# A change to a kernel

A Trainium2 kernel in raw Bass. Each change is traced through the code before it is run; then its result is given, and at the end why.

## The inputs

From the reference program:

~~~python
kernel_name = 'mk_seq_preln_d1_jaxref_r8_f4f777'
_drawn_inputs = setup_inputs
def setup_inputs(seed: int=0):
    np.random.seed(seed)
    _w = jnp.asarray
    def _L0_attn_setup():
        import jax, jax.numpy as jnp
        import numpy as np
        import math
        D = 128
        H = 16
        HEAD_D = D // H
        T = 256
        B = 4
        key = jax.random.key(seed)
        k1, k2, k3 = jax.random.split(key, 3)
        x = jax.random.normal(k1, (B, T, D), dtype=jnp.float32)
        w_attn = jax.random.normal(k2, (D, D + 2 * HEAD_D), dtype=jnp.float32) * (1.0 / math.sqrt(D))
        w_proj = jax.random.normal(k3, (D, D), dtype=jnp.float32) * (1.0 / math.sqrt(D))
        return {'x': x, 'w_attn': w_attn, 'w_proj': w_proj}
    _L0_attn_in = _L0_attn_setup()
    def _L0_ffn_setup():
        import jax, jax.numpy as jnp
        import numpy as np
        DIM = 128
        HEADS = 8
        NUM_EXPERTS = 8192
        NUM_KEYS = 32
        DIM_KEY = 64
        TOPK = 16
        def _rmsnorm(v, g):
            scale = jnp.sqrt(jnp.asarray(v.shape[-1], v.dtype))
            n = jnp.maximum(jnp.linalg.norm(v, axis=-1, keepdims=True), 1e-12)
            return v / n * g * scale
        key = jax.random.key(seed)
        ks = jax.random.split(key, 6)
        B, N = (2, 64)
        x = jax.random.normal(ks[0], (B, N, DIM), dtype=jnp.float32)
        gamma = jnp.ones((DIM,), dtype=jnp.float32)
        wq = jax.random.normal(ks[1], (2 * HEADS * DIM_KEY, DIM), dtype=jnp.float32) * 0.02
        keys = jax.random.normal(ks[2], (HEADS, NUM_KEYS, 2, DIM_KEY), dtype=jnp.float32) * 0.02
        table_down = jax.random.normal(ks[3], (NUM_EXPERTS, DIM), dtype=jnp.float32) * 0.02
        table_up = jax.random.normal(ks[4], (NUM_EXPERTS, DIM), dtype=jnp.float32) * 0.02
        return {'x': x, 'gamma': gamma, 'wq': wq, 'keys': keys, 'table_down': table_down, 'table_up': table_up}
    _L0_ffn_in = _L0_ffn_setup()
    _d = {'L0_attn_x': _L0_attn_in['x'], 'L0_attn_w_attn': _L0_attn_in['w_attn'], 'L0_attn_w_proj': _L0_attn_in['w_proj'], 'L0_ffn_gamma': _L0_ffn_in['gamma'], 'L0_ffn_wq': _L0_ffn_in['wq'], 'L0_ffn_keys': _L0_ffn_in['keys'], 'L0_ffn_table_down': _L0_ffn_in['table_down'], 'L0_ffn_table_up': _L0_ffn_in['table_up']}
    _x0 = _d['L0_attn_x']
    _d['L0_attn_x'] = jax.random.normal(jax.random.fold_in(jax.random.key(seed), 1), (16, 256, 128), dtype=_x0.dtype)
    del _x0
    return _d
def setup_inputs(seed=0):
    import zlib
    import numpy as np
    out = dict(_drawn_inputs(seed))
    spreads = {'L0_ffn_gamma': (1.0, 0.6)}
    factors = {'L0_ffn_wq': 8.0, 'L0_ffn_keys': 8.0, 'L0_ffn_table_down': 8.0, 'L0_ffn_table_up': 8.0}
    for name, (base, spread) in spreads.items():
        noise = np.random.default_rng([zlib.crc32(name.encode()), seed]).standard_normal(out[name].shape)
        drawn = base * np.exp(spread * noise) if base else spread * noise
        out[name] = jnp.asarray(drawn.astype(out[name].dtype))
    for name, factor in factors.items():
        out[name] = (out[name] * factor).astype(out[name].dtype)
    return out
~~~

## The kernel

This version passes the check below. Parts that the changes do not touch are left out, as marked.

~~~python
import concourse.bass as bass
from concourse import mybir
from contextlib import ExitStack
FP32 = mybir.dt.float32
BF16 = mybir.dt.bfloat16
FP16 = mybir.dt.float16
ALU = mybir.AluOpType
ACT = mybir.ActivationFunctionType
AX = mybir.AxisListType
P = 128
BATCHES, T, D = 16, 256, 128
TILES = T // P
H, HD = 16, 8
FH, KEYS, DK = 8, 32, 64
EXPERTS = KEYS * KEYS
CH = EXPERTS // P
TOPK = 16
LISTS = 2 * FH
LN_EPS = 1e-5
MASKED = -float(2 ** 100)
LOWEST = -3.0e38
SIM_PEAK = float(2 ** 15)
Q_PIECE = (0, 0, 0, 1, 1, 2)
K_PIECE = (0, 1, 2, 0, 1, 0)
STACK = len(Q_PIECE) * HD
PAIR_BLOCKS = ((0, 1, 16), (1, 1, 8), (2, 2, 5), (4, 4, 3), (8, 8, 1))
PAIRS = sum(na * nb for _, na, nb in PAIR_BLOCKS)
BANK = 512
MAX_STEPS = 12
def later(batch):
    return not isinstance(batch, int) or batch > 0
def held(eng, value):
    return value if isinstance(value, int) else eng.to_reg(value)
def build(nc, x, w_attn, w_proj, gamma, wq, keys, down, up, consts, out):
    ctx = ExitStack()
    with ctx:
        def sb(name, shape, dt=FP32):
            return ctx.enter_context(nc.sbuf_tensor(name, shape, dt))
        raised = {}
        def signal(name, per_batch=1):
            sem = ctx.enter_context(nc.semaphore(name))
            raised[sem] = per_batch
            return sem
        def at(sem, batch, n):
            return batch * raised[sem] + n
        def every(sem, batch):
            return at(sem, batch, raised[sem])
        q_scratch = nc.dram_tensor("q_scratch", (P, 3, T), BF16, kind="Internal").ap()
        SEL = P + 2 * BANK + T
# ... lines 50 to 62 left out
        wu = sb("wu", [P, CH, D])
        xin = sb("xin", [P, TILES, D])
        stat1 = sb("stat1", [P, TILES, 6])
        mv1 = sb("mv1", [P, TILES, 2])
        rstd1 = sb("rstd1", [P, TILES])
        half_neg = sb("half_neg", [P, TILES])
        ln_tmp = sb("ln_tmp", [P, TILES])
        xhat = sb("xhat", [P, TILES, D])
        xhat_t = sb("xhat_t", [P, T])
        qk_piece = sb("qk_piece", [P, 3, 2 * T], BF16)
# ... lines 73 to 109 left out
        size = sb("size", [P, TILES, FH])
        cut = sb("cut", [P, TILES, FH])
        shifted = sb("shifted", [P, TILES, FH, TOPK])
        exps = sb("exps", [P, TILES, FH, TOPK])
        total = sb("total", [P, TILES, FH])
        log_total = sb("log_total", [P, TILES, FH])
        neg_lse = sb("neg_lse", [P, TILES, FH])
        cut_arg = sb("cut_arg", [P, TILES, FH])
        cut_prob = sb("cut_prob", [P, TILES, FH])
        prob = sb("prob", [P, TILES * FH, EXPERTS])
        acc = sb("acc", [P, TILES, EXPERTS])
        act_t = sb("act_t", [P, CH, T])
        gated_t = sb("gated_t", [P, CH, T])
        fin = sb("fin", [P, TILES, D])
        consts_f, wqs, keyt, wkey_sq, all_ones = [
            prob[:, :, :].rearrange("p a b -> p (a b)")[0:rows, end - width:end] for rows, width, end in (
                (P, SEL + EXPERTS, SEL + EXPERTS), (DK, LISTS * D, 6 * EXPERTS), (DK, LISTS * KEYS, 13 * BANK),
                (P, LISTS * KEYS, 14 * BANK), (P, P, 15 * BANK))]
        score = [ctx.enter_context(nc.psum_tensor(f"score{n}", [P, EXPERTS], FP32)) for n in range(2)]
        att = [ctx.enter_context(nc.psum_tensor(f"att{n}", [P, BANK], FP32)) for n in range(2)]
        misc = [ctx.enter_context(nc.psum_tensor(f"misc{n}", [P, BANK], FP32)) for n in range(2)]
        weights_in = signal("weights_in")
        wa_in = signal("wa_in")
        ident_in = signal("ident_in")
        consts_in = signal("consts_in")
        ones_in = signal("ones_in")
        setup_pool = signal("setup_pool", 5)
        setup_dve = signal("setup_dve")
        wkey_made = signal("wkey_made")
        wkey_read = signal("wkey_read")
        setup_done = signal("setup_done", 2)
        x_in = signal("x_in", 16)
        ln1_step = signal("ln1_step", 5)
        rstd1_made = signal("rstd1_made")
        xhat_made = signal("xhat_made", 2)
        xhat_tp = signal("xhat_tp")
        xhat_t_made = signal("xhat_t_made")
        qk_made = signal("qk_made")
        v_made = signal("v_made")
        qk_high = signal("qk_high")
        qk_rest_made = signal("qk_rest_made")
        qk_middle = signal("qk_middle")
        qk_low = signal("qk_low")
        v_next_made = signal("v_next_made")
        scratch_in = signal("scratch_in", 16)
        stack_in = signal("stack_in", 16 * 2 * len(Q_PIECE))
        max_scores = signal("max_scores", MAX_STEPS)
        max_kept = signal("max_kept", MAX_STEPS)
        max_step = signal("max_step", 6)
        max_tp = signal("max_tp")
        max_t_made = signal("max_t_made")
        max_row_in = signal("max_row_in", 16)
        att_scores = signal("att_scores", MAX_STEPS)
        att_probs = signal("att_probs", MAX_STEPS)
        v_copied = signal("v_copied")
        av_made = signal("av_made")
        y_inverse = signal("y_inverse")
        y_t_made = signal("y_t_made")
        proj_made = signal("proj_made")
        xres_in = signal("xres_in", 16)
        x2_made = signal("x2_made")
        ln2_step = signal("ln2_step", 6)
        scale2_made = signal("scale2_made")
        xn_made = signal("xn_made", 2)
        xn_tp = signal("xn_tp")
        xn_t_made = signal("xn_t_made")
        sim_made = signal("sim_made", 2)
        sim_kept = signal("sim_kept", 2)
        unit_step = signal("unit_step", 6)
# ... lines 179 to 185 left out
        SELECT = 3 * LISTS + len(PAIR_BLOCKS) + 1 + 3 * FH + 1
# ... lines 187 to 206 left out
        def schedule(eng, prologue, iteration):
            prologue()
            iteration(0, d=False, f=True, a=True, p=True)
            with eng.Fori(1, BATCHES - 2) as i:
                iteration(i, d=True, f=True, a=True, p=True)
            iteration(BATCHES - 2, d=True, f=True, a=True, p=False)
            iteration(BATCHES - 1, d=True, f=True, a=False, p=False)
            iteration(BATCHES, d=True, f=False, a=False, p=False)
        @block.sync
        def _(eng):
            x_v = x.rearrange("b (j p) d -> b p j d", p=P)
            out_v = out.rearrange("b (j p) d -> b p j d", p=P)
            def load_x(b):
                value = held(eng, at(xhat_made, b, 0))
                if later(b):
                    eng.wait_ge(setup_dve, 1)
                    eng.wait_ge(xhat_made, value)
                eng.dma_start(xin[:, :, :], x_v[b]).then_inc(x_in, 16)
            def load_residual(b):
                value = held(eng, at(x2_made, b, 0))
                if later(b):
                    eng.wait_ge(setup_dve, 1)
                    eng.wait_ge(x2_made, value)
                eng.dma_start(xres[:, :, :], x_v[b]).then_inc(xres_in, 16)
# ... lines 231 to 250 left out
            def place_max_row(b):
                value = held(eng, every(max_t_made, b))
                used = held(eng, at(att_scores, b, 0))
                eng.wait_ge(max_t_made, value)
                if later(b):
                    eng.wait_ge(att_scores, used)
                row = q_stack[STACK:STACK + 1, :, :].rearrange("o h (j t) -> o (h j) t", t=P)
                eng.dma_start(row, max_t[:, :]).then_inc(max_row_in, 16)
            def store(b):
                value = held(eng, every(fin_made, b))
                eng.wait_ge(setup_dve, 1)
                eng.wait_ge(fin_made, value)
                eng.dma_start(out_v[b], fin[:, :, :]).then_inc(out_stored, 16)
            def prologue():
                load_x(0)
                eng.dma_start(ident[:, :], consts[:, 0:P]).then_inc(ident_in, 16)
                eng.dma_start(wa[:, :], w_attn).then_inc(wa_in, 16)
                eng.dma_start(consts_f, consts).then_inc(consts_in, 16)
                load_x(1)
                for dst, src in ((wp[:, :], w_proj), (gam[:, :], gamma), (wqs[:, :], wq.rearrange("k l d -> k (l d)")),
                                 (keyt[:, :], keys), (wdt[:, :], down),
                                 (wu[:, :, :], up.rearrange("(c p) d -> p c d", p=P))):
                    eng.dma_start(dst, src).then_inc(weights_in, 16)
                eng.wait_ge(setup_dve, 3)
                eng.dma_start(k_stack[STACK:STACK + 1, :], ones_row).then_inc(ones_in, 16)
                stack_pieces(0)
                load_residual(0)
                place_max_row(0)
                stack_pieces(1)
            def iteration(i, d, f, a, p):
                if p:
                    load_x(i + 2)
                if a:
                    load_residual(i + 1)
                    place_max_row(i + 1)
                if d:
                    store(i - 1)
                if p:
                    stack_pieces(i + 2)
            schedule(eng, prologue, iteration)
            eng.wait_ge(out_stored, every(out_stored, BATCHES - 1))
        @block.gpsimd
        def _(eng):
            def rstd(b):
                eng.wait_ge(ln1_step, every(ln1_step, b))
                if later(b):
                    eng.wait_ge(xhat_made, at(xhat_made, b, 0))
                eng.tensor_tensor(rstd1[:, :], ln_tmp[:, :], half_neg[:, :], ALU.pow).then_inc(rstd1_made, 1)
            def qk_low_piece(b):
                eng.wait_ge(qk_middle, every(qk_middle, b))
                if later(b):
                    eng.wait_ge(stack_in, at(stack_in, b, 0))
                    eng.wait_ge(scratch_in, at(scratch_in, b, 0))
                eng.tensor_tensor(qk_piece[:, 2, :], qk_rest[:, :], qk_piece[:, 1, :],
                                  ALU.subtract).then_inc(qk_low, 1)
            def scale(b):
                eng.wait_ge(ln2_step, every(ln2_step, b))
                if later(b):
                    eng.wait_ge(xn_made, at(xn_made, b, 0))
                eng.tensor_tensor(scale2[:, :], bounded[:, :], half_neg[:, :], ALU.pow).then_inc(scale2_made, 1)
            def sim_low_piece(b, j):
                eng.wait_ge(sim_high, at(sim_high, b, j + 1))
                if later(b):
                    eng.wait_ge(piece_tp, at(piece_tp, b, 0))
                v = sim[:, j, :].rearrange("p (h k) -> p h k", h=FH)
                eng.tensor_tensor(pieces[:, j, :, 1, :], v, pieces[:, j, :, 0, :],
                                  ALU.subtract).then_inc(sim_low, 1)
            def add_head(b, j, h):
                eng.wait_ge(prob_masked, at(prob_masked, b, j * FH + h + 1))
                if h == 1:
                    if later(b):
                        eng.wait_ge(acc_tp, at(acc_tp, b, 0))
                    so_far = prob[:, j * FH, :]
                else:
                    eng.wait_ge(acc_added, at(acc_added, b, j * (FH - 1) + h - 1))
                    so_far = acc[:, j, :]
                eng.tensor_tensor(acc[:, j, :], so_far, prob[:, j * FH + h, :], ALU.add).then_inc(acc_added, 1)
            def prologue():
                eng.memset(half_neg[:, :], -0.5).then_inc(setup_pool, 1)
                eng.memset(v_blocks[:, :, :], 0.0).then_inc(setup_pool, 1)
                eng.memset(one_blocks[:, :], 0.0).then_inc(setup_pool, 1)
                eng.memset(all_ones[:, :], 1.0).then_inc(setup_pool, 1)
                eng.wait_ge(setup_pool, 4)
                eng.memset(one_blocks[:, :].rearrange("p (m w) -> p m w", m=4)[:, :, 0:HD],
                           1.0).then_inc(setup_pool, 1)
                rstd(0)
                rstd(1)
                qk_low_piece(0)
                eng.wait_ge(unit_step, 3)
                eng.tensor_tensor(unit_inv[:, :], unit[:, :], half_neg[:, 0:1], ALU.pow).then_inc(unit_step, 1)
                qk_low_piece(1)
                scale(0)
                sim_low_piece(0, 0)
                sim_low_piece(0, 1)
            def iteration(i, d, f, a, p):
                if p:
                    rstd(i + 2)
                if f:
                    add_head(i, 0, 1)
                if p:
                    qk_low_piece(i + 2)
                if f:
                    for h in range(2, 6):
                        add_head(i, 0, h)
                if a:
                    scale(i + 1)
                if f:
                    add_head(i, 0, 6)
                    add_head(i, 0, 7)
                if f and a:
                    for h in range(1, 5):
                        add_head(i, 1, h)
                if a:
                    sim_low_piece(i + 1, 0)
                    sim_low_piece(i + 1, 1)
                if f and a:
                    for h in range(5, FH):
                        add_head(i, 1, h)
            schedule(eng, prologue, iteration)
        @block.scalar
        def _(eng):
            def xhat_back(b):
                eng.wait_ge(xhat_tp, every(xhat_tp, b))
                if later(b):
                    eng.wait_ge(v_made, at(v_made, b, 0))
                eng.activation(xhat_t[:, :], misc[0][:, 0:T], ACT.Copy).then_inc(xhat_t_made, 1)
            def qk_high_piece(b):
                eng.wait_ge(qk_made, every(qk_made, b))
                if later(b):
                    eng.wait_ge(stack_in, at(stack_in, b, 0))
                    eng.wait_ge(scratch_in, at(scratch_in, b, 0))
                eng.activation(qk_piece[:, 0, :], misc[1][:, :], ACT.Copy).then_inc(qk_high, 1)
            def qk_middle_piece(b):
                eng.wait_ge(qk_rest_made, every(qk_rest_made, b))
                eng.activation(qk_piece[:, 1, :], qk_rest[:, :], ACT.Copy).then_inc(qk_middle, 1)
            def v_back(b):
                eng.wait_ge(v_made, every(v_made, b))
                if later(b):
                    eng.wait_ge(v_copied, at(v_copied, b, 0))
                eng.activation(v_next[:, :, :], misc[0][:, 0:TILES * HD].rearrange("p (j e) -> p j e", e=HD),
                               ACT.Copy).then_inc(v_next_made, 1)
            def copy_v(b):
                if later(b):
                    eng.wait_ge(av_made, at(av_made, b, 0))
                else:
                    eng.wait_ge(setup_pool, 5)
                eng.wait_ge(v_next_made, every(v_next_made, b))
                eng.activation(v_blocks[:, :, :].rearrange("p j (m w) -> p j m w", m=4)[:, :, :, 0:HD],
                               v_next[:, :, :].unsqueeze(2).broadcast_to([P, TILES, 4, HD]),
                               ACT.Copy).then_inc(v_copied, 1)
            def max_scores_back(b, u):
# ... lines 402 to 404 left out
                if u < 4:
                    dst = halves[0][:, 4 * u:4 * u + 4, 0, :]
                    src = att[u % 2][:, :].rearrange("p (h k) -> p h k", h=4)
                else:
                    dst = late_scores[:, 2 * (u - 4):2 * (u - 3), :].rearrange("p h k -> p (h k)")
                    src = att[u % 2][:, :]
                eng.activation(dst, src, ACT.Copy).then_inc(max_kept, 1)
            def max_back(b):
                eng.wait_ge(max_tp, every(max_tp, b))
                if later(b):
                    eng.wait_ge(max_row_in, at(max_row_in, b, 0))
                eng.activation(max_t[:, :], misc[0][0:H * TILES, 0:P], ACT.Copy).then_inc(max_t_made, 1)
            def att_exp(b, u):
                if u == 0 and later(b):
                    eng.wait_ge(av_made, at(av_made, b, 0))
                eng.wait_ge(att_scores, at(att_scores, b, u + 1))
                if u < 8:
                    dst = probs0[:, 2 * u:2 * u + 2, :].rearrange("p h t -> p (h t)")
                else:
                    dst = probs1[:, 4 * (u - 8):4 * (u - 7), :].rearrange("p h t -> p (h t)")
                eng.activation(dst, att[u % 2][:, :], ACT.Exp, scale=float(HD) ** -0.5).then_inc(att_probs, 1)
            def copy_x2(b):
                eng.wait_ge(x2_made, every(x2_made, b))
                if later(b):
                    eng.wait_ge(fin_made, at(fin_made, b, 0))
                eng.activation(x2_kept[:, :, :], x2[:, :, :], ACT.Copy).then_inc(x2_copied, 1)
            def xn_back(b):
                eng.wait_ge(xn_tp, every(xn_tp, b))
                if later(b):
                    eng.wait_ge(hidden, at(hidden, b, 0))
                    eng.wait_ge(sim_made, at(sim_made, b, 0))
                eng.activation(xn_t[:, :], misc[0][:, 0:T], ACT.Copy).then_inc(xn_t_made, 1)
            def sim_back(b, j):
                eng.wait_ge(sim_made, at(sim_made, b, j + 1))
                if later(b):
                    eng.wait_ge(select_step, at(select_step, b, 0))
                    eng.wait_ge(sim_low, at(sim_low, b, 0))
                eng.activation(sim[:, j, :], misc[1 - j][:, :], ACT.Copy).then_inc(sim_kept, 1)
            def sim_high_piece(b, j):
                eng.wait_ge(sim_kept, at(sim_kept, b, j + 1))
                if later(b):
                    eng.wait_ge(piece_tp, at(piece_tp, b, 0))
                v = sim[:, j, :].rearrange("p (h k) -> p h k", h=FH)
                eng.activation(pieces[:, j, :, 0, :], v, ACT.Copy).then_inc(sim_high, 1)
            def pieces_back(b, j):
                eng.wait_ge(piece_tp, at(piece_tp, b, j + 1))
                if later(b):
                    eng.wait_ge(scores_made, at(scores_made, b, 0))
                eng.activation(pieces_t[:, j, :, :].rearrange("p h t -> p (h t)"),
                               misc[j][:, :].bitcast(FP16), ACT.Copy).then_inc(piece_t_made, 1)
            def activate(b, n):
                eng.wait_ge(hidden, at(hidden, b, n + 1))
                if later(b):
                    eng.wait_ge(gated, at(gated, b, 0))
                eng.activation(act_t[:, 4 * n:4 * n + 4, :].rearrange("p c t -> p (c t)"),
                               score[n][:, :], ACT.Gelu).then_inc(act_made, 1)
            def best_exp(b, j):
                eng.wait_ge(shifted_made, at(shifted_made, b, j + 1))
                if not later(b):
                    eng.wait_ge(unit_step, 6)
                eng.activation(exps[:, j, :, :].rearrange("p h k -> p (h k)"),
                               shifted[:, j, :, :].rearrange("p h k -> p (h k)"), ACT.Exp,
                               scale=unit[:, :]).then_inc(exps_made, 1)
            def log_sum(b, j):
                eng.wait_ge(total_made, at(total_made, b, j + 1))
                eng.activation(log_total[:, j, :], total[:, j, :], ACT.Ln).then_inc(log_made, 1)
            def threshold(b, j):
                eng.wait_ge(cut_arg_made, at(cut_arg_made, b, j + 1))
                eng.activation(cut_prob[:, j, :], cut_arg[:, j, :], ACT.Exp).then_inc(cut_prob_made, 1)
# ... lines 474 to 483 left out
            def prologue():
                xhat_back(0)
                qk_high_piece(0)
                v_back(0)
                copy_v(0)
                qk_middle_piece(0)
                xhat_back(1)
                for u in range(MAX_STEPS):
                    max_scores_back(0, u)
                max_back(0)
                for u in range(MAX_STEPS):
                    att_exp(0, u)
                qk_high_piece(1)
                v_back(1)
                qk_middle_piece(1)
                xn_back(0)
                sim_back(0, 0)
                sim_back(0, 1)
                sim_high_piece(0, 0)
                sim_high_piece(0, 1)
# ... lines 504 to 555 left out
                    threshold(i, 1)
                    for h in range(3):
                        pair_probs(i, 1, h)
                if a:
                    xn_back(i + 1)
                if f:
                    pair_probs(i, 1, 3)
                    pair_probs(i, 1, 4)
                if a:
                    sim_back(i + 1, 0)
                if f:
                    for h in range(5, FH):
                        pair_probs(i, 1, h)
                if a:
                    sim_back(i + 1, 1)
                    sim_high_piece(i + 1, 0)
                    sim_high_piece(i + 1, 1)
            schedule(eng, prologue, iteration)
        @block.vector
        def _(eng):
            def ln1(b):
                eng.wait_ge(x_in, every(x_in, b))
                for j in range(TILES):
                    eng.bn_stats(stat1[:, j, :], xin[:, j, :]).then_inc(ln1_step, 1)
                value = held(eng, at(ln1_step, b, TILES))
                if later(b):
                    eng.wait_ge(setup_dve, 1)
                eng.wait_ge(ln1_step, value)
                for j in range(TILES):
                    eng.bn_aggr(mv1[:, j, :], stat1[:, j, :]).then_inc(ln1_step, 1)
                eng.wait_ge(ln1_step, at(ln1_step, b, 2 * TILES))
                if later(b):
                    eng.wait_ge(rstd1_made, at(rstd1_made, b, 0))
                eng.tensor_scalar(ln_tmp[:, :], mv1[:, :, 1], LN_EPS, None, ALU.add).then_inc(ln1_step, 1)
            def make_xhat(b):
                eng.wait_ge(rstd1_made, every(rstd1_made, b))
                eng.wait_ge(ln1_step, every(ln1_step, b))
                if later(b):
                    eng.wait_ge(xhat_tp, at(xhat_tp, b, 0))
                for j in range(TILES):
                    eng.tensor_scalar(xhat[:, j, :], xin[:, j, :], mv1[:, j, 0:1], rstd1[:, j:j + 1],
                                      ALU.subtract, ALU.mult).then_inc(xhat_made, 1)
            def qk_remainder(b):
                eng.wait_ge(qk_high, every(qk_high, b))
                eng.wait_ge(qk_made, every(qk_made, b))
                if later(b):
                    eng.wait_ge(qk_low, at(qk_low, b, 0))
                eng.tensor_tensor(qk_rest[:, :], misc[1][:, :], qk_piece[:, 0, :],
                                  ALU.subtract).then_inc(qk_rest_made, 1)
            def fold_max(b, first, last):
                if first == 0:
                    eng.wait_ge(max_kept, every(max_kept, b))
                    eng.tensor_tensor(halves[0][:, :, 1, :], late_scores[:, :, 0:P], late_scores[:, :, P:T],
                                      ALU.max).then_inc(max_step, 1)
                for n in range(max(first, 1), min(last, 5)):
                    eng.wait_ge(max_step, at(max_step, b, n))
                    wide = halves[n - 1][:, :, :, :].rearrange("p h j k -> p (h j) k")
                    half = wide.shape[2] // 2
                    eng.tensor_tensor(halves[n][:, :, :, :].rearrange("p h j k -> p (h j) k"), wide[:, :, 0:half],
                                      wide[:, :, half:2 * half], ALU.max).then_inc(max_step, 1)
                if last < 6:
                    return
                eng.wait_ge(max_step, at(max_step, b, 5))
                if later(b):
                    eng.wait_ge(max_tp, at(max_tp, b, 0))
                eng.tensor_reduce(neg_max[:, :, :], halves[4][:, :, :, :], AX.X, ALU.max,
                                  negate=True).then_inc(max_step, 1)
            def make_y(b):
                if later(b):
                    eng.wait_ge(proj_made, at(proj_made, b, 0))
                eng.wait_ge(av_made, every(av_made, b))
                eng.reciprocal(y_t[:, :], misc[0][:, T:2 * T]).then_inc(y_inverse, 1)
                eng.wait_ge(y_inverse, every(y_inverse, b))
                eng.tensor_tensor(y_t[:, :], misc[0][:, 0:T], y_t[:, :], ALU.mult).then_inc(y_t_made, 1)
            def make_x2(b):
                eng.wait_ge(proj_made, every(proj_made, b))
# ... lines 632 to 650 left out
                eng.tensor_scalar(bounded[:, :], mv2[:, :, 1], LN_EPS, 1e-24 / D, ALU.add,
                                  ALU.mult).then_inc(ln2_step, 1)
                eng.wait_ge(ln2_step, at(ln2_step, b, 2 * TILES + 1))
                eng.tensor_tensor(bounded[:, :], mv2[:, :, 1], bounded[:, :], ALU.max).then_inc(ln2_step, 1)
            def make_xn(b):
# ... lines 656 to 659 left out
                for j in range(TILES):
                    eng.tensor_scalar(xn[:, j, :], x2[:, j, :], mv2[:, j, 0:1], scale2[:, j:j + 1],
                                      ALU.subtract, ALU.mult).then_inc(xn_made, 1)
            def select_keys(b, j):
                n = j * SELECT
                keys_of = [sim[:, j, l * KEYS:(l + 1) * KEYS] for l in range(LISTS)]
                value = held(eng, at(sim_kept, b, j + 1))
                eng.wait_ge(setup_dve, 1)
                eng.wait_ge(sim_kept, value)
                for l in range(LISTS):
                    eng.max(top[:, l, 0:8], keys_of[l]).then_inc(select_step, 1)
                for half in range(2):
                    value = held(eng, at(select_step, b, n + (half + 1) * LISTS // 2))
                    eng.wait_ge(setup_dve, 1)
                    eng.wait_ge(select_step, value)
                    for l in range(half * LISTS // 2, (half + 1) * LISTS // 2):
                        eng.match_replace(left[:, l, :], top[:, l, 0:8], keys_of[l], LOWEST).then_inc(select_step, 1)
                n += LISTS
                for half in range(2):
                    value = held(eng, at(select_step, b, n + (half + 1) * LISTS // 2))
                    eng.wait_ge(setup_dve, 1)
                    eng.wait_ge(select_step, value)
                    for l in range(half * LISTS // 2, (half + 1) * LISTS // 2):
                        eng.max(top[:, l, 8:16], left[:, l, :]).then_inc(select_step, 1)
                n += 2 * LISTS
                col = 0
                for a0, na, nb in PAIR_BLOCKS:
                    if a0 + na > 8 or nb > 8:
                        eng.wait_ge(select_step, at(select_step, b, n))
                    dst = cand[:, :, col:col + na * nb].rearrange("p h (a b) -> p h a b", b=nb)
                    xs = top[:, 0:LISTS:2, a0:a0 + na].unsqueeze(3).broadcast_to([P, FH, na, nb])
                    ys = top[:, 1:LISTS:2, 0:nb].unsqueeze(2).broadcast_to([P, FH, na, nb])
                    eng.tensor_tensor(dst, xs, ys, ALU.add).then_inc(select_step, 1)
                    col += na * nb
                ends = top[:, :, 0:TOPK:TOPK - 1].rearrange("p (h a) e -> p h a e", a=2)
                eng.tensor_reduce(size[:, j, :], ends, AX.XY, ALU.add,
                                  apply_absolute_value=True).then_inc(select_step, 1)
            def select_pairs(b, j):
# ... lines 698 to 720 left out
                eng.tensor_tensor(shifted[:, j, :, :], best[:, j, :, :],
                                  best[:, j, :, 0:1].broadcast_to([P, FH, TOPK]),
                                  ALU.subtract).then_inc(shifted_made, 1)
                eng.scalar_tensor_tensor(cut[:, j, :], size[:, j, :], -float(2 ** -21), best[:, j, :, TOPK - 1],
                                         ALU.mult, ALU.add).then_inc(select_step, 1)
            def sum_best(b, j):
                eng.wait_ge(exps_made, at(exps_made, b, j + 1))
                eng.tensor_reduce(total[:, j, :], exps[:, j, :, :], AX.X, ALU.add).then_inc(total_made, 1)
            def log_sum_exp(b, j):
                if later(b):
                    eng.wait_ge(prob_made, at(prob_made, b, 0))
                eng.wait_ge(log_made, at(log_made, b, j + 1))
                eng.scalar_tensor_tensor(neg_lse[:, j, :], best[:, j, :, 0], neg_unit[:, :],
                                         log_total[:, j, :], ALU.mult, ALU.subtract).then_inc(lse_step, 1)
                eng.wait_ge(select_step, at(select_step, b, (j + 1) * SELECT))
                eng.wait_ge(lse_step, at(lse_step, b, j + 1))
                eng.scalar_tensor_tensor(cut_arg[:, j, :], cut[:, j, :], unit[:, :],
                                         neg_lse[:, j, :], ALU.mult, ALU.add).then_inc(cut_arg_made, 1)
            def mask(b, j, h):
                g = j * FH + h
                if h == 0:
                    eng.wait_ge(cut_prob_made, at(cut_prob_made, b, j + 1))
                eng.wait_ge(prob_made, at(prob_made, b, g + 1))
                eng.scalar_tensor_tensor(prob[:, g, :], prob[:, g, :], cut_prob[:, j, h:h + 1], prob[:, g, :],
                                         ALU.is_ge, ALU.mult).then_inc(prob_masked, 1)
            def add_late_head(h):
                g = FH + h
                eng.wait_ge(prob_masked, at(prob_masked, BATCHES - 1, g + 1))
                if h == 1:
                    eng.wait_ge(acc_tp, at(acc_tp, BATCHES - 1, 0))
                else:
                    eng.wait_ge(late_added, h - 1)
                so_far = prob[:, FH, :] if h == 1 else acc[:, 1, :]
                eng.tensor_tensor(acc[:, 1, :], so_far, prob[:, g, :], ALU.add).then_inc(late_added, 1)
            def gate(b, j):
                eng.wait_ge(act_made, every(act_made, b))
                if later(b):
                    eng.wait_ge(down_made, at(down_made, b, 0))
                eng.wait_ge(acc_tp, at(acc_tp, b, j + 1))
                toks = slice(j * P, (j + 1) * P)
                eng.tensor_tensor(gated_t[:, :, toks], score[j][:, :].rearrange("p (c t) -> p c t", t=P),
                                  act_t[:, :, toks], ALU.mult).then_inc(gated, 1)
            def finish(b):
                eng.wait_ge(down_made, every(down_made, b))
                eng.wait_ge(x2_copied, every(x2_copied, b))
                if later(b):
                    eng.wait_ge(out_stored, at(out_stored, b, 0))
                eng.tensor_tensor(fin[:, :, :].rearrange("p j d -> p (j d)"),
                                  x2_kept[:, :, :].rearrange("p j d -> p (j d)"),
                                  misc[1][:, 0:TILES * D], ALU.add).then_inc(fin_made, 1)
            def prologue():
                ln1(0)
                make_xhat(0)
                eng.wait_ge(consts_in, 16)
                eng.tensor_copy(cb[:, :], consts_f[:, 0:SEL]).then_inc(setup_dve, 1)
                eng.tensor_copy(ident_h[:, :], consts_f[:, 0:P]).then_inc(setup_dve, 1)
                eng.tensor_copy(sel[:, :], consts_f[:, SEL:SEL + EXPERTS]).then_inc(setup_dve, 1)
                qk_remainder(0)
                ln1(1)
                make_xhat(1)
                eng.wait_ge(wkey_made, 1)
                eng.tensor_scalar(wkey[:, :], score[0][:, BANK:2 * BANK], gam[:, 0:1], None,
                                  ALU.mult).then_inc(wkey_read, 1)
                eng.wait_ge(wkey_read, 1)
                eng.tensor_tensor(wkey_sq[:, :], wkey[:, :], wkey[:, :], ALU.mult).then_inc(unit_step, 1)
                eng.wait_ge(weights_in, 6 * 16)
                eng.tensor_scalar(wdt[:, :], wdt[:, :], gam[:, 0:1], None, ALU.mult).then_inc(setup_done, 1)
                eng.wait_ge(norms_made, 1)
                eng.tensor_reduce(unit[:, :], score[0][:, 0:BANK], AX.X, ALU.max).then_inc(unit_step, 1)
                eng.wait_ge(unit_step, 2)
                eng.tensor_scalar(unit[:, :], unit[:, :], 1e-30, D / SIM_PEAK ** 2, ALU.max,
                                  ALU.mult).then_inc(unit_step, 1)
                eng.wait_ge(unit_step, 4)
                eng.tensor_scalar(wkey[:, :], wkey[:, :], unit_inv[:, :], None, ALU.mult).then_inc(setup_done, 1)
                eng.reciprocal(unit[:, :], unit_inv[:, :]).then_inc(unit_step, 1)
                eng.wait_ge(unit_step, 5)
                eng.tensor_scalar(neg_unit[:, :], unit[:, :], -1.0, None, ALU.mult).then_inc(unit_step, 1)
                fold_max(0, 0, 6)
                qk_remainder(1)
                make_y(0)
                make_x2(0)
                make_xn(0)
            def iteration(i, d, f, a, p):
                if f:
                    select_keys(i, 0)
                    select_pairs(i, 0)
                if a:
                    fold_max(i + 1, 0, 1)
                if f:
                    sum_best(i, 0)
                if d:
                    gate(i - 1, 0)
                if a:
                    fold_max(i + 1, 1, 6)
                if d:
                    gate(i - 1, 1)
                if p:
                    ln1(i + 2)
                if f:
                    log_sum_exp(i, 0)
                if p:
                    make_xhat(i + 2)
                if f:
                    select_keys(i, 1)
                if d:
                    finish(i - 1)
                if f:
                    select_pairs(i, 1)
                    mask(i, 0, 0)
                    mask(i, 0, 1)
                if p:
                    qk_remainder(i + 2)
                if f:
                    sum_best(i, 1)
                    for h in range(2, FH):
                        mask(i, 0, h)
                    log_sum_exp(i, 1)
                if a:
                    make_y(i + 1)
                if f:
                    mask(i, 1, 0)
                if a:
                    make_x2(i + 1)
                if f:
                    mask(i, 1, 1)
                if a:
                    make_xn(i + 1)
                if f:
                    if not a:
                        add_late_head(1)
                    for h in range(2, FH):
                        mask(i, 1, h)
                        if not a:
                            add_late_head(h)
            schedule(eng, prologue, iteration)
        @block.tensor
        def _(eng):
            def fold_keys():
                eng.wait_ge(weights_in, 6 * 16)
                for l in range(LISTS):
                    ins = eng.matmul(score[0][:, BANK + l * KEYS:BANK + (l + 1) * KEYS], wqs[:, l * D:(l + 1) * D],
                                     keyt[:, l * KEYS:(l + 1) * KEYS], start=True, stop=True)
                ins.then_inc(wkey_made, 1)
            def two_transposes(bank, src, sig):
                for j in range(TILES):
                    ins = eng.transpose(bank[:, j * P:(j + 1) * P], src[:, j, :], ident[:, :])
                ins.then_inc(sig, 1)
            def xhat_transpose(b, reader, of_batch):
                eng.wait_ge(xhat_made, every(xhat_made, b))
                eng.wait_ge(reader, every(reader, of_batch))
                two_transposes(misc[0], xhat, xhat_tp)
            def project_qkv(b, reader, of_batch):
                eng.wait_ge(xhat_t_made, every(xhat_t_made, b))
# ... lines 874 to 881 left out
            def scores_for_max(b, u):
# ... lines 883 to 886 left out
                elif u == 1:
                    if later(b):
                        eng.wait_ge(x2_made, at(x2_made, b, 0))
                else:
                    eng.wait_ge(max_kept, at(max_kept, b, u - 1))
                bank = att[u % 2]
                nh, nk, h0, j = (4, P, 4 * u, 0) if u < 4 else (2, T, 2 * (u - 4), 1)
                for n in range(nh):
                    eng.matmul(bank[:, n * nk:(n + 1) * nk], q_stack[0:STACK, h0 + n, j * P:(j + 1) * P],
# ... lines 896 to 899 left out
            def max_transpose(b):
                eng.wait_ge(max_step, every(max_step, b))
                if later(b):
                    eng.wait_ge(piece_t_made, at(piece_t_made, b - 1, 1))
                else:
                    eng.wait_ge(xhat_t_made, at(xhat_t_made, b + 1, 1))
                eng.transpose(misc[0][0:H * TILES, 0:P], neg_max[:, :, :].rearrange("p h j -> p (h j)"),
                              ident[:, :]).then_inc(max_tp, 1)
            def scores_for_probs(b, u):
# ... lines 909 to 912 left out
                if u < 2:
                    eng.wait_ge(max_kept, every(max_kept, b))
                else:
                    eng.wait_ge(att_probs, at(att_probs, b, u - 1))
                bank = att[u % 2]
                if u < 8:
                    nq, k, q = T, k_stack[:, 0:P], q_stack[:, 2 * u:2 * u + 2, :]
                else:
                    nq, k, q = P, k_stack[:, P:T], q_stack[:, 4 * (u - 8):4 * (u - 7), P:T]
                eng.matmul(bank[:, :], k, q, start=True, stop=False)
                early = bank[:, :].rearrange("p (n t) -> p n t", t=nq)[:, :, 0:P]
                eng.matmul(early, ident_bf, mask_t[:, 0:BANK // nq, :], start=False, stop=True).then_inc(att_scores, 1)
            def weigh_values(b, j, heads, reader, of_batch):
                if j == 0:
                    eng.wait_ge(v_copied, every(v_copied, b))
                    eng.wait_ge(reader, every(reader, of_batch))
                    eng.wait_ge(att_probs, at(att_probs, b, 8))
                else:
                    eng.wait_ge(att_probs, every(att_probs, b))
                for m in heads:
                    for n in range(2):
                        for g in range(4):
                            block = (one_blocks[:, :] if n else v_blocks[:, j, :])[:, 32 * m:32 * m + 32]
                            rows = misc[0][32 * g:32 * g + 32, n * T:(n + 1) * T]
                            if j == 0:
                                eng.matmul(rows, block, probs0[:, 4 * g + m, :], start=m + n == 0, stop=False)
                            else:
                                ins = eng.matmul(rows[:, P:T], block, probs1[:, 4 * g + m, :], start=False,
                                                 stop=m + n == 4)
                if j == 1:
                    ins.then_inc(av_made, 1)
            def project_y(b):
                eng.wait_ge(y_t_made, every(y_t_made, b))
                for j in range(TILES):
                    ins = eng.matmul(att[1][:, j * D:(j + 1) * D], y_t[:, j * P:(j + 1) * P], wp[:, :],
                                     start=True, stop=True)
                ins.then_inc(proj_made, 1)
            def xn_transpose(b, reader, of_batch):
                eng.wait_ge(xn_made, every(xn_made, b))
                eng.wait_ge(reader, every(reader, of_batch))
                two_transposes(misc[0], xn, xn_tp)
            def key_scores(b, j, reader, of_batch):
                eng.wait_ge(reader, every(reader, of_batch))
                eng.wait_ge(xn_t_made, every(xn_t_made, b))
                eng.matmul(misc[1 - j][:, :], xn_t[:, j * P:(j + 1) * P], wkey[:, :],
                           start=True, stop=True).then_inc(sim_made, 1)
            def hidden_chunks(b, n):
                if later(b):
                    eng.wait_ge(gated, at(gated, b - 1, n + 1))
                for c in range(4 * n, 4 * n + 4):
                    ins = eng.matmul(score[n][:, (c % 4) * T:(c % 4 + 1) * T], wdt[:, c * P:(c + 1) * P],
                                     xn_t[:, :], start=True, stop=True)
                ins.then_inc(hidden, 1)
# ... lines 966 to 973 left out
            def pair_scores(b, j, h):
                g = j * FH + h
                if h == 0:
                    eng.wait_ge(piece_t_made, at(piece_t_made, b, j + 1))
                if g < 2:
                    eng.wait_ge(act_made, at(act_made, b, g + 1))
                else:
                    eng.wait_ge(prob_made, at(prob_made, b, g - 1))
                for half in range(2):
                    cols = slice(half * BANK, (half + 1) * BANK)
                    ins = eng.matmul(score[g % 2][:, cols], pieces_t[:, j, h, :], sel[:, cols],
                                     start=True, stop=True)
                ins.then_inc(scores_made, 1)
            def acc_transposes(b, j):
                eng.wait_ge(prob_made, at(prob_made, b, TILES * FH - 1 + j))
                if j == 1 and isinstance(b, int) and b == BATCHES - 1:
                    eng.wait_ge(late_added, FH - 1)
                else:
                    eng.wait_ge(acc_added, at(acc_added, b, (FH - 1) * (j + 1)))
                for c in range(CH):
                    ins = eng.transpose(score[j][:, c * P:(c + 1) * P], acc[:, j, c * P:(c + 1) * P], ident[:, :])
                ins.then_inc(acc_tp, 1)
            def expert_output(b, j, of_batch):
                eng.wait_ge(piece_t_made, every(piece_t_made, of_batch))
                eng.wait_ge(gated, at(gated, b, j + 1))
                for c in range(CH):
                    ins = eng.matmul(misc[1][:, j * D:(j + 1) * D], gated_t[:, c, j * P:(j + 1) * P],
                                     wu[:, c, :], start=c == 0, stop=c == CH - 1)
                ins.then_inc(down_made, 1)
            def prologue():
                eng.wait_ge(ident_in, 16)
                xhat_transpose(0, setup_pool, 0)
                eng.wait_ge(wa_in, 16)
                project_qkv(0, xhat_t_made, 0)
                fold_keys()
                xhat_transpose(1, v_next_made, 0)
                eng.wait_ge(unit_step, 1)
                eng.matmul(score[0][:, 0:BANK], all_ones[:, :], wkey_sq[:, :], start=True,
                           stop=True).then_inc(norms_made, 1)
                eng.wait_ge(setup_dve, 3)
                for u in range(MAX_STEPS):
                    scores_for_max(0, u)
                max_transpose(0)
                for u in range(MAX_STEPS):
                    scores_for_probs(0, u)
                project_qkv(1, qk_rest_made, 0)
                weigh_values(0, 0, range(4), v_next_made, 1)
                weigh_values(0, 1, range(4), v_next_made, 1)
                project_y(0)
                eng.wait_ge(setup_done, 2)
                xn_transpose(0, v_next_made, 1)
                key_scores(0, 0, qk_rest_made, 1)
                key_scores(0, 1, qk_rest_made, 1)
            def iteration(i, d, f, a, p):
# ... lines 1028 to 1043 left out
                if d:
                    expert_output(i - 1, 0, i if f else i - 1)
                if a:
                    for u in range(4):
                        scores_for_probs(i + 1, u)
                if p:
                    xhat_transpose(i + 2, max_t_made, i + 1)
                if d:
                    expert_output(i - 1, 1, i if f else i - 1)
                if a:
                    scores_for_probs(i + 1, 4)
                    scores_for_probs(i + 1, 5)
                if f:
                    pair_scores(i, 0, 0)
                if a:
                    scores_for_probs(i + 1, 6)
                    scores_for_probs(i + 1, 7)
                if f:
                    pair_scores(i, 0, 1)
                if p:
                    project_qkv(i + 2, fin_made if d else piece_t_made, i - 1 if d else i)
                if a:
                    scores_for_probs(i + 1, 8)
                    scores_for_probs(i + 1, 9)
                if f:
                    pair_scores(i, 0, 2)
                if a:
                    scores_for_probs(i + 1, 10)
                    scores_for_probs(i + 1, 11)
                if f:
                    pair_scores(i, 0, 3)
                    for m in range(4):
                        if a:
                            weigh_values(i + 1, 0, [m], v_next_made if p else max_t_made, i + 2 if p else i + 1)
                        pair_scores(i, 0, 4 + m)
                if a:
                    weigh_values(i + 1, 1, range(4), v_next_made if p else max_t_made, i + 2 if p else i + 1)
                if f:
                    pair_scores(i, 1, 0)
                    pair_scores(i, 1, 1)
                if a:
                    project_y(i + 1)
                if f:
                    pair_scores(i, 1, 2)
                if a:
                    xn_transpose(i + 1, y_t_made, i + 1)
                if f:
                    pair_scores(i, 1, 3)
                    pair_scores(i, 1, 4)
                if a:
                    key_scores(i + 1, 0, qk_rest_made if p else fin_made, i + 2 if p else i - 1)
                if f:
                    pair_scores(i, 1, 5)
                if a:
                    key_scores(i + 1, 1, qk_rest_made if p else fin_made, i + 2 if p else i - 1)
                if f:
                    pair_scores(i, 1, 6)
                    pair_scores(i, 1, 7)
            schedule(eng, prologue, iteration)
def constants():
    import numpy as np
    eye = np.eye(P, dtype=np.float32)
    q, k = np.arange(P)[:, None], np.arange(P)[None, :]
    tri = np.where(k > q, np.float32(MASKED), np.float32(0))
    masks = [np.tile(tri, (1, 4)), np.tile(tri.T, (1, 4))]
    pair = np.arange(EXPERTS)
    spread = np.concatenate([(np.arange(KEYS)[:, None] == pair // KEYS),
                             (np.arange(KEYS)[:, None] == pair % KEYS)]).astype(np.float32)
    return np.hstack([eye] + masks + [np.ones((P, T), np.float32), np.vstack([spread, spread])])
def kernel(L0_attn_x, L0_attn_w_attn, L0_attn_w_proj, L0_ffn_gamma, L0_ffn_wq, L0_ffn_keys,
           L0_ffn_table_down, L0_ffn_table_up):
    import numpy as np
    import concourse.bacc as bacc
    from concourse.bass_utils import run_bass_kernel_spmd
# ... lines 1118 to 1130 left out
    args = [nc.dram_tensor(n, a.shape, mybir.dt.from_np(a.dtype), kind="ExternalInput").ap()
            for n, a in arrays.items()]
    out = nc.dram_tensor("out", (BATCHES, T, D), FP32, kind="ExternalOutput").ap()
# ... lines 1134 to 1137 left out
~~~

## The check

Each version is built for the chip and then run in the instruction-level simulator with its race detector on. The run must end, and the outputs must be finite and agree with the reference within bounds. A version can fail by a data race, a semaphore race, a deadlock, NaN or inf, wrong values, a read of memory that it has not written, or a refusal by the build. The simulator fills memory that was never written with NaN and refuses most reads of bytes that still belong to an earlier tile. The race detector takes semaphore waits and drains, with what follows from them, as order. Queue order serves between TensorE's matmuls and transposes, except in the row-tile case below; on another engine it does not order a compute instruction's write after an earlier compute instruction's read, whatever the distance. It also counts as data races, when nothing orders them, two engines on one PSUM bank and 32-partition quadrant, reads included; two matmuls from different row tiles of one tiling mode into one bank and quadrant; and two Pool instructions in which different Q7 cores both read or both write the same 16 partitions, the cores being counted from each operand's start partition. A wait on an engine's compute instruction covers its earlier compute instructions. Most reads of SBUF or PSUM bytes last written under another tensor's name are refused, padding included.

## Change 1, to the kernel above

~~~diff
--- before.py
+++ after.py
@@ -1077,9 +1077,12 @@
                             weigh_values(i + 1, 0, [m], v_next_made if p else max_t_made, i + 2 if p else i + 1)
                         pair_scores(i, 0, 4 + m)
                 if a:
-                    weigh_values(i + 1, 1, range(4), v_next_made if p else max_t_made, i + 2 if p else i + 1)
+                    weigh_values(i + 1, 1, [0, 1], v_next_made if p else max_t_made, i + 2 if p else i + 1)
                 if f:
                     pair_scores(i, 1, 0)
+                if a:
+                    weigh_values(i + 1, 1, [2, 3], v_next_made if p else max_t_made, i + 2 if p else i + 1)
+                if f:
                     pair_scores(i, 1, 1)
                 if a:
                     project_y(i + 1)
~~~

### Trace

1. The diff has one hunk, in the tensor engine's `iteration`. The single call `weigh_values(i + 1, 1, range(4), ...)` becomes one call with heads `[0, 1]` before `pair_scores(i, 1, 0)` and one with `[2, 3]` after it. It touches `misc[0]` (PSUM, one bank of 512 fp32), `v_blocks`, `one_blocks`, `probs1`, `score[0]` through the neighbour, and the semaphores `att_probs`, `av_made`, `scores_made` and `prob_made`. The prologue call keeps `range(4)`.

2. Are all matmuls still issued, with the right flags? Each call runs m over its heads, n over 0..1 and g over 0..3, so 16 plus 16 equals the former 32. `start=False` holds for all of j == 1. `stop=m + n == 4` holds only at m=3, n=1, which sits in the second call. The skill page on PSUM says `last_mm` has no observable effect on hardware, and an accumulation left open over `pair_scores(i, 1, 0)` is harmless in itself. That neighbour writes `score[0]` (g=8), another tensor. The accumulation arithmetic is unchanged.

3. Do the waits move? For j == 1 only `eng.wait_ge(att_probs, every(att_probs, b))` runs. It is repeated in the second call with the same value and is already met there. No wait is lost, and `reader` is not used on this branch. No new wait cycle appears: `pair_scores(i, 1, 0)` waits for `prob_made` at (i, 7), which does not depend on `av_made` of i+1 in the printed lines. `pair_probs` is partly left out.

4. What of the increment? `if j == 1: ins.then_inc(av_made, 1)` stands at the end of the function, so every j == 1 call raises `av_made`. The declaration is `signal("av_made")`, one per batch. Prologue: value 1. Iteration 0: the first call makes 2, the second makes 3. Iteration 1: 4, then 5. Iteration 14 (the last with a=True): 30 after its first call, 31 after its second. The waits count 1 per batch, so 16 would be the final value expected.

5. Who waits on it? `make_y(b)`: `eng.wait_ge(av_made, every(av_made, b))`, that is b + 1. In iteration 0 it is `make_y(1)` with threshold 2, which heads [0, 1] already meet. Then `eng.reciprocal(y_t[:, :], misc[0][:, T:2 * T])` reads all 128 partitions of columns 256..511.

6. Does something else hold the Vector engine until heads [2, 3] are done? Before `make_y(1)` it runs `mask(0, 0, h)` up to h=7, needing `prob_made` 8, and `log_sum_exp(0, 1)`, needing `log_made` 2. `make_y`'s other wait is `proj_made` at (1, 0) = 1, raised by the prologue's `project_y(0)`. `pair_scores(0, 0, 7)` precedes the first half on the tensor queue, and nothing listed comes from after the second half. `mask(0, 1, 0)`, which needs g=8, follows `make_y(1)`.

7. Does something hold the tensor engine until the read is over? Between the halves `pair_scores(0, 1, 0)` waits for `prob_made` 7 and `act_made` is not used (g=8). The second half waits only on `att_probs`. The first wait on `y_t_made` is in `project_y(1)`, after both halves. So the matmuls with m=2, 3 write `misc[0][32g:32g+32, n*T+P:(n+1)*T]` with no order against the reciprocal, nor against the multiply that reads columns 0..255. It is the same bank and all four quadrants.

8. Do later trips repair it? No: `make_y(2)` waits for 3, reached at the end of iteration 0, before any `weigh_values(2, ...)` at all. The drift widens by one each trip. `copy_v` and `att_exp` also wait on `av_made` at (b, 0) and so are released early; `copy_v(2)` waits for 2 and could overwrite `v_blocks` while heads [2, 3] of batch 1 still read it.

9. Could it be a semaphore race? All increments of `av_made` come from tensor matmuls, which the skill's TensorE page says complete in program order. The wait for 2 is therefore met by one definite increment, only too early.

10. Ranking: the earliest fault is iteration 0, `make_y(1)` reading `misc[0]` while the m=2, 3 matmuls are unordered with it. Wrong values would follow from the same early release, since the sums lack their second-half keys for those heads, but the missing order comes first. The forecast is a data race on PSUM `misc[0]`.

Verdict before the run: it fails with a data race (chance of passing: 2 in 100).

### Result

The version failed with a data race.

~~~text
PsumBankConflict: PSUM bank conflict (core 0): DVE READ(misc0) and the earlier PE WRITE(misc0) both use PSUM bank 6, partitions 0-31, and nothing orders them: the earlier instruction is PE instruction #346 and engine DVE is only synchronized with PE instructions through #331.
Prior Instruction I-3212 :  PE Matmult out=[dt.float32@misc0_set+384:[[512, 32], [1, 128]]] in=[dt.float32@probs1_set+384:[[2048, 128], [1, 128]], dt.float32@one_blocks_set+96:[[160, 128], [1, 32]]] start_tensor_calc=False stop_tensor_calc=True tile_size=(128, 32) tile_position=(0, 0) 
Current Instruction I-1625 : DVE Reciprocal wait:S[av_made]>=2 out=[dt.float32@y_t_set:[[256, 128], [1, 256]]] in=[dt.float32@misc0_set+256:[[512, 128], [1, 256]]]  update:S[y_inverse]++1
~~~

## Trying a fix

Steps 4, 5 and 7 found it. `S[av_made]>=2` passes at PE #331, the last matmul of heads [0, 1]. Two `pair_scores` matmuls later, #346 is the thirteenth of the second call: m=3, n=1, g=0, `misc0_set+384`. Only the call that holds head 3 may raise `av_made`.

~~~diff
--- before.py
+++ after.py
@@ -940,5 +940,5 @@
                                 ins = eng.matmul(rows[:, P:T], block, probs1[:, 4 * g + m, :], start=False,
                                                  stop=m + n == 4)
-                if j == 1:
+                if j == 1 and 3 in heads:
                     ins.then_inc(av_made, 1)
             def project_y(b):
~~~

The increment now sits on the last matmul of the second call, once per batch, and the prologue's `range(4)` still contains 3. `make_y`, `copy_v` and `att_exp` thus regain counts covering all 32 matmuls. The new risk is a cycle through `pair_scores(i, 1, 0)`, now before the increment; it waits for `prob_made` 7, which `make_y(i + 1)` follows on the Vector engine. The left-out scalar order leaves a small doubt. Chance of passing: 94 in 100.

The patched version passed the check.

The run confirms that one increment, in the call that holds head 3, cures the fault; the patched version was not run on a chip. Both halves stay around `pair_scores(i, 1, 0)`, and no overlap is given up. Declaring `signal("av_made", 2)` would also need a second increment from the prologue's single call. The forecast names one wait of `pair_scores(i, 1, 0)`; at `h == 0` it also waits on `piece_t_made`.

## Why change 1 failed

The rule is in the code's own count: `signal("av_made")` promises one increment per batch, and `every(av_made, b)` takes it as the end of that batch's matmuls. Before the change, the single `range(4)` call kept this by raising it on its last matmul.

On a chip it could go wrong as well: the Trainium skill's PSUM page reports `PSUM_COLLISION` and corrupted reads for a TensorE write beside a VectorE read in one bank and quadrant.

The trace in hindsight. The forecast was right. Step 4 decided it by finding the increment at the end of every j == 1 call; steps 5 to 7 carried it to the exact pair in the message.

Step 8 is false in two details. It says "reached at the end of iteration 0"; 3 is reached by the second `weigh_values` call there, with `project_y(1)` and later matmuls still to come. Its conclusion about `make_y(2)` stands. It also says that `att_exp` is released early. Only its wait on `av_made` is: `att_exp(b, 0)` then waits for `att_scores`, raised by a matmul that the tensor engine issues after both calls for the batch before. Steps 3 and 7 also name too few waits: `pair_scores(0, 1, 0)` has h == 0, so it waits on `piece_t_made` as well; the message shows that this wait did not order the read either.

The result bears out step 6's answer: nothing else ordered the read. The overwrite by `copy_v(2)` in step 8 is not shown: its call is not printed, and if it stands in iteration 1, `xn_back(1)` before it waits for `xn_tp`, which the tensor engine raises after heads [2, 3]. With one increment per batch the patched version has no early release, and its pass bears out step 3's view that the split brings no wait cycle, which the partly unseen `pair_probs` had left open.

To carry over. When a call that signals completion is split into several calls, count the increments per batch against the declared number, and check which matmuls each waiter's threshold now covers.
